# A change to a kernel

A Trainium2 kernel in Tile for eight cores. Each change is traced through the code before it is run; then its result is given, and at the end why.

## The inputs

From the reference program:

~~~python
kernel_name = 'mk_flamingo_gated_d1_seqx_r8_f49a71'
~~~

The reference program's inputs, by name, type and shape, before any split over the cores:

~~~text
x: bfloat16 [32, 64, 128]
ctx_1024: bfloat16 [32, 64, 128]
g_xattn: bfloat16 [1]
g_ffn: bfloat16 [1]
L0_xattn_wq: bfloat16 [128, 128]
L0_xattn_bq: bfloat16 [128]
L0_xattn_wk: bfloat16 [128, 128]
L0_xattn_bk: bfloat16 [128]
L0_xattn_wv: bfloat16 [128, 128]
L0_xattn_bv: bfloat16 [128]
L0_xattn_wo: bfloat16 [128, 128]
L0_xattn_bo: bfloat16 [128]
L0_ffn_Wr: bfloat16 [128, 8]
L0_ffn_br: bfloat16 [8]
L0_ffn_Wg: bfloat16 [8, 128, 512]
L0_ffn_Wu: bfloat16 [8, 128, 512]
L0_ffn_Wd: bfloat16 [8, 512, 128]
~~~

## The kernel

This version passes the check below.

~~~python
from concourse import mybir
BF = mybir.dt.bfloat16
F32 = mybir.dt.float32
ALU = mybir.AluOpType
ACT = mybir.ActivationFunctionType
AX = mybir.AxisListType
ET = mybir.EngineType
E_ = 8
D = 128
H = 512
SCALE = 8 ** -0.5
NEG = -3.0e38
def input_shard_spec():
    mesh = ("core_a", "core_b", "hbm")
    return {"x": (mesh, None, None), "ctx_1024": (mesh, None, None)}
def kernel(tc, ins, outs):
    nc = tc.nc
    out = outs[0]
    V, S, G, T, SP = nc.vector, nc.scalar, nc.gpsimd, nc.tensor, nc.sync
    with tc.sbuf_pool(name="c", bufs=1) as cp, tc.sbuf_pool(name="h", bufs=3) as hp_, tc.psum_pool(
        name="big", bufs=4
    ) as pb, tc.psum_pool(name="pm", bufs=4) as pm, tc.manual_schedule(
        engines={ET.PE, ET.Activation, ET.DVE, ET.Pool}
    ):
        x_sb = cp.tile([128, 2, D], BF, name="x_sb")
        c_sb = cp.tile([128, 2, D], BF, name="c_sb")
        wq = cp.tile([128, D], BF, name="wq")
        wk = cp.tile([128, D], BF, name="wk")
        wv = cp.tile([128, D], BF, name="wv")
        wo = cp.tile([128, D], BF, name="wo")
        bqk = cp.tile([128, 2], BF, name="bqk")
        rows = cp.tile([1, 2, D], BF, name="rows")
        bc = cp.tile([128, 10], BF, name="bc")
        wr_sb = cp.tile([128, E_], BF, name="wr_sb")
        wg = cp.tile([128, E_, H], BF, name="wg")
        wu = cp.tile([128, E_, H], BF, name="wu")
        wd = cp.tile([128, E_, 4, D], BF, name="wd")
        S.preload_act_table_set("natural_log_exp_and_others")
        SP.dma_start(out=x_sb[:], in_=ins["x"].rearrange("(t s) q d -> (s q) t d", t=2))
        SP.dma_start(out=c_sb[:], in_=ins["ctx_1024"].rearrange("(t s) q d -> (s q) t d", t=2))
        SP.dma_start(out=wk[:], in_=ins["L0_xattn_wk"][:, :])
        SP.dma_start(out=wq[:], in_=ins["L0_xattn_wq"][:, :])
        SP.dma_start(out=bqk[:, 1:2], in_=ins["L0_xattn_bk"][:].unsqueeze(1))
        SP.dma_start(out=wv[:], in_=ins["L0_xattn_wv"][:, :])
        SP.dma_start(out=wo[:], in_=ins["L0_xattn_wo"][:, :])
        SP.dma_start(out=wr_sb[:], in_=ins["L0_ffn_Wr"][:, :])
        SP.dma_start(out=rows[0:1, 1, :], in_=ins["L0_xattn_bo"][:].unsqueeze(0))
        SP.dma_start(out=bc[:, 8:9], in_=ins["g_xattn"][:].unsqueeze(0).to_broadcast([128, 1]))
        SP.dma_start(out=bc[:, 9:10], in_=ins["g_ffn"][:].unsqueeze(0).to_broadcast([128, 1]))
        SP.dma_start(out=bc[:, 0:8], in_=ins["L0_ffn_br"][:].unsqueeze(0).to_broadcast([128, 8]))
        def load_w(which, e):
            s = slice(e, e + 2)
            if which == "d":
                SP.dma_start(out=wd[:, s, :, :], in_=ins["L0_ffn_Wd"][s].rearrange("e (p c) d -> p e c d", c=4))
            else:
                dst, src = (wg, "L0_ffn_Wg") if which == "g" else (wu, "L0_ffn_Wu")
                SP.dma_start(out=dst[:, s, :], in_=ins[src][s].rearrange("e d h -> d e h"))
        for w, e in (("g", 0), ("g", 2), ("u", 0), ("g", 4), ("g", 6), ("u", 2), ("d", 0), ("u", 4), ("d", 2), ("u", 6), ("d", 4), ("d", 6)):
            load_w(w, e)
        ident = cp.tile([128, 128], BF, name="ident")
        identf = cp.tile([128, 128], F32, name="identf")
        maskn = cp.tile([128, 64], BF, name="maskn")
        maskt = cp.tile([128, 64], BF, name="maskt")
        id64x = cp.tile([128, 64, 8], BF, name="id64x")
        kmask = cp.tile([128, 8], F32, name="kmask")
        kmx = cp.tile([128, 8, 64], BF, name="kmx")
        blk = cp.tile([128, 128], BF, name="blk")
        ones = cp.tile([1, 128], BF, name="ones")
        om = cp.tile([128, 128], BF, name="om")
        mhalf = cp.tile([128, 1], F32, name="mhalf")
        mone = cp.tile([128, 2], F32, name="mone")
        eps = cp.tile([128, 1], F32, name="eps")
        vx = cp.tile([128, 2, 16, 9], BF, name="vx")
        V.memset(ident[:], 1.0)
        V.memset(maskn[:], 0.0)
        V.memset(maskt[:], 0.0)
        V.memset(mhalf[:], -0.5)
        V.memset(mone[:], -1.0)
        V.memset(eps[:], 1e-5)
        V.memset(blk[:], 0.0)
        V.memset(blk[0:64, 0:64], 1.0)
        V.memset(blk[64:128, 64:128], 1.0)
        V.memset(ones[:], 1.0)
        V.memset(om[:], 1.0 / 128)
        V.memset(vx[:, :, :, 8], 1.0)
        G.affine_select(out=ident[:], in_=ident[:], pattern=[[-1, 128]], compare_op=ALU.is_equal, fill=0.0, base=0, channel_multiplier=1)
        for m, sg_ in ((maskn, 1), (maskt, -1)):
            for h in range(2):
                sl = slice(64 * h, 64 * h + 64)
                G.affine_select(out=m[sl, :], in_=m[sl, :], pattern=[[-sg_, 64]], compare_op=ALU.is_ge, fill=NEG, base=0, channel_multiplier=sg_)
        G.dma_start(out=bqk[:, 0:1], in_=ins["L0_xattn_bq"][:].unsqueeze(1))
        G.dma_start(out=rows[0:1, 0, :], in_=ins["L0_xattn_bv"][:].unsqueeze(0))
        V.tensor_tensor(
            out=id64x[:], in0=ident[:, 0:64].unsqueeze(2).to_broadcast([128, 64, 8]),
            in1=ident[:, 64:128].unsqueeze(2).to_broadcast([128, 64, 8]), op=ALU.add,
        )
        V.tensor_reduce(out=kmask[:], in_=ident[:].rearrange("p (r h j) -> p h r j", r=2, j=8), axis=AX.XY, op=ALU.max)
        V.tensor_copy(out=kmx[:], in_=kmask[:].unsqueeze(2).to_broadcast([128, 8, 64]))
        smat = {}
        stm = {}
        def score_bank(t, b):
            z = pb.tile([128, 8, 64], F32, name=f"s{t}{b}", tag="big")
            T.matmul(out=z[:], lhsT=ident[:], rhs=maskn[:].unsqueeze(1).to_broadcast([128, 8, 64]), start=True, stop=False, skip_group_check=True)
            smat[t, b] = z
        def score_t_bank(t, b):
            z = pb.tile([128, 64, 8], F32, name=f"st{t}{b}", tag="big")
            T.matmul(out=z[:], lhsT=ident[:], rhs=maskt[:].unsqueeze(2).to_broadcast([128, 64, 8]), start=True, stop=False, skip_group_check=True)
            stm[t, b] = z
        xn = cp.tile([128, 2, D], BF, name="xn")
        st = cp.tile([128, 2, 6], F32, name="st")
        mv = cp.tile([128, 2, 2], F32, name="mv")
        rs = cp.tile([128, 2, 1], F32, name="rs")
        wT = cp.tile([128, 4, 128], BF, name="wT")
        cT = cp.tile([128, 2, 128], BF, name="cT")
        xnT = cp.tile([128, 2, 128], BF, name="xnT")
        kb = cp.tile([128, 4, 64], BF, name="kb")
        kbig = cp.tile([128, 4, 8, 64], BF, name="kbig")
        qT = cp.tile([128, 2, 128], BF, name="qT")
        bqkf = cp.tile([128, 2], F32, name="bqkf")
        def ln_sum(t, src, st_, mv_):
            V.bn_stats(out=st_[:, t, :], in_=src)
            V.bn_aggr(out=mv_[:, t, :], in_=st_[:, t, :])
        def rstd_act(t, mv_, rs_):
            S.activation(out=rs_[:, t, :], in_=mv_[:, t, 1:2], func=ACT.Ln, bias=eps[:])
            S.activation(out=rs_[:, t, :], in_=rs_[:, t, :], func=ACT.Exp, scale=-0.5)
        def rstd_pool(t, mv_, rs_):
            V.tensor_scalar(out=rs_[:, t, :], in0=mv_[:, t, 1:2], scalar1=1e-5, scalar2=None, op0=ALU.add)
            G.tensor_tensor(out=rs_[:, t, :], in0=rs_[:, t, :], in1=mhalf[:], op=ALU.pow)
        def w_t(i, w):
            pw = pm.tile([128, 128], BF, name="pw", tag="m")
            T.transpose(out=pw[:], in_=w[:], identity=ident[:])
            if i == 1:
                V.tensor_copy(out=wT[:, i, :], in_=pw[:])
            else:
                S.copy(out=wT[:, i, :], in_=pw[:])
        def norm1(t):
            V.tensor_scalar(out=xn[:, t, :], in0=x_sb[:, t, :], scalar1=mv[:, t, 0:1], scalar2=rs[:, t, :], op0=ALU.subtract, op1=ALU.mult)
        def xn_trans(t):
            pxn = pm.tile([128, 128], BF, name="pxn", tag="m")
            T.transpose(out=pxn[:], in_=xn[:, t, :], identity=ident[:])
            if t == 0:
                V.tensor_copy(out=xnT[:, t, :], in_=pxn[:])
            else:
                S.copy(out=xnT[:, t, :], in_=pxn[:])
        def warm(n):
            pz = pm.tile([128, 512], F32, name="pz", tag="m")
            T.matmul(out=pz[:, 0:n], lhsT=ident[:], rhs=kmx[:].rearrange("p a b -> p (a b)")[:, 0:n], start=True, stop=True)
        def q_proj(t):
            pq = pm.tile([128, 128], F32, name="pq", tag="m")
            T.matmul(out=pq[:], lhsT=wT[:, 1, :], rhs=xnT[:, t, :], start=True, stop=True)
            S.activation(out=qT[:, t, :], in_=pq[:], func=ACT.Identity, bias=bqkf[:, 0:1], scale=SCALE)
        def k_bias(t):
            S.activation(out=kb[:, 2 * t : 2 * t + 2], in_=pk[:, 2 * t : 2 * t + 2], func=ACT.Identity, bias=bqkf[:, 1:2])
        def k_mask(eng, ss):
            n = ss.stop - ss.start
            eng.tensor_tensor(out=kbig[:, ss], in0=kb[:, ss].unsqueeze(2).to_broadcast([128, n, 8, 64]), in1=kmx[:].unsqueeze(1).to_broadcast([128, n, 8, 64]), op=ALU.mult)
        def scores(t, b):
            r = slice(64 * b, 64 * b + 64)
            for s2 in range(2):
                T.matmul(
                    out=smat[t, b][64 * s2 : 64 * s2 + 64], lhsT=qT[r, t, 64 * s2 : 64 * s2 + 64],
                    rhs=kbig[r, 2 * t + s2, :, :], start=False, stop=True, skip_group_check=True,
                )
        def scores_t(t, b):
            r = slice(64 * b, 64 * b + 64)
            for hs in range(8):
                for s2 in range(2):
                    T.matmul(
                        out=stm[t, b][64 * s2 : 64 * s2 + 64, :, hs], lhsT=kbig[r, 2 * t + s2, hs, :],
                        rhs=qT[r, t, 64 * s2 : 64 * s2 + 64], start=False, stop=False, skip_group_check=True,
                    )
        score_bank(0, 0)
        score_bank(0, 1)
        score_t_bank(0, 0)
        score_t_bank(0, 1)
        ln_sum(0, x_sb[:, 0, :], st, mv)
        rstd_act(0, mv, rs)
        ln_sum(1, x_sb[:, 1, :], st, mv)
        pc = pm.tile([128, 2, 128], BF, name="pc", tag="m")
        for t in range(2):
            T.transpose(out=pc[:, t, :], in_=c_sb[:, t, :], identity=ident[:])
        V.tensor_copy(out=cT[:], in_=pc[:])
        w_t(0, wk)
        norm1(0)
        warm(384)
        pwq = pm.tile([128, 128], BF, name="pwq", tag="m")
        T.transpose(out=pwq[:], in_=wq[:], identity=ident[:])
        pk = pm.tile([128, 4, 64], F32, name="pk", tag="m")
        T.matmul(out=pk[:], lhsT=wT[:, 0, :], rhs=cT[:].rearrange("p a (b c) -> p (a b) c", c=64), start=True, stop=True)
        V.tensor_copy(out=bqkf[:, 1:2], in_=bqk[:, 1:2])
        xn_trans(0)
        k_bias(0)
        k_bias(1)
        V.tensor_copy(out=wT[:, 1, :], in_=pwq[:])
        warm(256)
        G.tensor_scalar(out=bqkf[:, 0:1], in0=bqk[:, 0:1], scalar1=SCALE, scalar2=None, op0=ALU.mult)
        rstd_pool(1, mv, rs)
        k_mask(V, slice(0, 2))
        q_proj(0)
        k_mask(G, slice(3, 4))
        norm1(1)
        scores(0, 0)
        scores(0, 1)
        k_mask(V, slice(2, 3))
        xn_trans(1)
        nmx = cp.tile([128, 2, 2, 8], BF, name="nmx")
        pT = {}
        dgs = {}
        def row_max(t, b):
            V.tensor_reduce(out=nmx[:, t, b, :], in_=smat[t, b][:], axis=AX.X, op=ALU.max, negate=True)
        def max_diag(t, b):
            dgs[t, b] = dg = hp_.tile([128, 64, 8], BF, name="dg")
            V.tensor_tensor(out=dg[:], in0=id64x[:], in1=nmx[:, t, b, :].unsqueeze(1).to_broadcast([128, 64, 8]), op=ALU.mult)
        def sub_exp(t, b):
            T.matmul(out=stm[t, b][:], lhsT=blk[:], rhs=dgs[t, b][:], start=False, stop=True, skip_group_check=True)
            p = cp.tile([128, 8, 64], BF, name=f"p{t}{b}")
            S.activation(out=p[:], in_=stm[t, b][:].rearrange("p a c -> p c a"), func=ACT.Exp)
            pT[t, b] = p
        pos = {}
        def attend(t, b):
            if b == 0:
                pos[t] = pm.tile([128, 16, 9], F32, name="po", tag="m")
            for hs in range(8):
                for s2 in range(2):
                    r = slice(64 * s2, 64 * s2 + 64)
                    T.matmul(out=pos[t][r, 8 * b + hs, :], lhsT=pT[t, b][r, hs, :], rhs=vx[r, t, 8 * b + hs, :], start=True, stop=True)
        x1 = cp.tile([128, 2, D], F32, name="x1")
        wrc = cp.tile([128, E_], F32, name="wrc")
        ri = cp.tile([128, 2, 16, 1], F32, name="ri")
        on = cp.tile([128, 2, 128], BF, name="on")
        oT = cp.tile([128, 2, 128], BF, name="oT")
        st2 = cp.tile([128, 2, 6], F32, name="st2")
        mv2 = cp.tile([128, 2, 2], F32, name="mv2")
        rs2 = cp.tile([128, 2, 1], F32, name="rs2")
        xn2 = cp.tile([128, 2, D], BF, name="xn2")
        xn2T = cp.tile([128, 2, 128], BF, name="xn2T")
        x1T = cp.tile([128, 2, 128], F32, name="x1T")
        xsT = cp.tile([128, 2, E_, 128], BF, name="xsT")
        lg = cp.tile([128, 2, E_], F32, name="lg")
        m8 = cp.tile([128, 2, 8], F32, name="m8")
        ex = cp.tile([128, 2, E_], F32, name="ex")
        sm = cp.tile([128, 2, 1], F32, name="sm")
        gt = cp.tile([128, 2, E_], BF, name="gt")
        def o_recip(t):
            V.reciprocal(out=ri[:, t], in_=pos[t][:, :, 8:9])
        def o_norm(t):
            V.tensor_tensor(out=on[:, t, :].rearrange("p (h c) -> p h c", c=8), in0=pos[t][:, :, 0:8], in1=ri[:, t].to_broadcast([128, 16, 8]), op=ALU.mult)
        def o_trans(t):
            pot = pm.tile([128, 128], BF, name="pot", tag="m")
            T.transpose(out=pot[:], in_=on[:, t, :], identity=ident[:])
            if t == 0:
                V.tensor_copy(out=oT[:, t, :], in_=pot[:])
            else:
                S.copy(out=oT[:, t, :], in_=pot[:])
        pas = {}
        def o_bias(t):
            pas[t] = pm.tile([128, 128], F32, name="pa", tag="m")
            T.matmul(out=pas[t][:], lhsT=ones[0:1, :], rhs=rows[0:1, 1, :], start=True, stop=False)
        def o_proj(t):
            T.matmul(out=pas[t][:], lhsT=oT[:, t, :], rhs=wT[:, 3, :], start=False, stop=True)
        def add_attn(t):
            pa = pas[t]
            V.scalar_tensor_tensor(out=x1[:, t, :], in0=pa[:], scalar=tg[:, 0:1], in1=x_sb[:, t, :], op0=ALU.mult, op1=ALU.add)
        def x1_trans(t):
            px1 = pm.tile([128, 128], F32, name="px1", tag="m")
            T.transpose(out=px1[:], in_=x1[:, t, :], identity=identf[:])
            S.copy(out=x1T[:, t, :], in_=px1[:])
        def norm2(t):
            V.tensor_scalar(out=xn2[:, t, :], in0=x1[:, t, :], scalar1=mv2[:, t, 0:1], scalar2=rs2[:, t, :], op0=ALU.subtract, op1=ALU.mult)
        def xn2_trans(t):
            pn2 = pm.tile([128, 128], BF, name="pn2", tag="m")
            T.transpose(out=pn2[:], in_=xn2[:, t, :], identity=ident[:])
            if t == 0:
                V.tensor_copy(out=xn2T[:, t, :], in_=pn2[:])
            else:
                S.copy(out=xn2T[:, t, :], in_=pn2[:])
        prs = {}
        mk = cp.tile([128, 2, E_], F32, name="mk")
        def logits(t):
            prs[t] = pr = pm.tile([128, E_], F32, name="pr", tag="m")
            T.matmul(out=pr[:], lhsT=x1T[:, t, :], rhs=wrc[:], start=True, stop=True)
        def route_l(t):
            V.scalar_tensor_tensor(out=lg[:, t, :], in0=prs[t][:], scalar=rs2[:, t, :], in1=bc[:, 0:8], op0=ALU.mult, op1=ALU.add)
        def route_m(t):
            V.max(out=m8[:, t, :], in_=lg[:, t, :])
            V.tensor_scalar(out=sm[:, t, :], in0=m8[:, t, 0:1], scalar1=m8[:, t, 1:2], scalar2=-0.5, op0=ALU.add, op1=ALU.mult)
            S.activation(out=ex[:, t, :], in_=lg[:, t, :], func=ACT.Tanh, bias=sm[:, t, :])
            V.tensor_scalar(out=mk[:, t, :], in0=lg[:, t, :], scalar1=m8[:, t, 1:2], scalar2=tg[:, 2:3], op0=ALU.is_ge, op1=ALU.mult)
        def route_g(t):
            V.scalar_tensor_tensor(out=gt[:, t, :], in0=ex[:, t, :], scalar=1.0, in1=mk[:, t, :], op0=ALU.add, op1=ALU.mult)
        def gates(t, e0, n):
            es = slice(e0, e0 + n)
            pg = pm.tile([128, 4, 128], F32, name="pg", tag="m")
            for e in range(n):
                T.matmul(out=pg[:, e, :], lhsT=gt[:, t, e0 + e : e0 + e + 1].to_broadcast([128, 128]), rhs=ident[:], start=True, stop=True)
            xb = xn2T[:, t, :].unsqueeze(1).to_broadcast([128, n, 128])
            if t == 0 and e0 < 4:
                V.tensor_tensor(out=xsT[:, t, es, :], in0=pg[:, 0:n], in1=xb, op=ALU.mult)
            else:
                gb = hp_.tile([128, 4, 128], BF, name="gb")
                S.copy(out=gb[:, 0:n], in_=pg[:, 0:n])
                G.tensor_tensor(out=xsT[:, t, es, :], in0=gb[:, 0:n], in1=xb, op=ALU.mult)
        sgs = {}
        hhs = {}
        pys = {}
        every = [cp.tile([128, 8, D], BF, name=f"every{t}") for t in range(2)]
        mine = [cp.tile([128, D], BF, name=f"mine{t}") for t in range(2)]
        def gate_proj(t, e):
            wge = wg[:, e, :].rearrange("p (m c) -> p c m", c=4)
            g = pb.tile([128, 4, 128], F32, name="g", tag="big")
            for c in range(4):
                T.matmul(out=g[:, c, :], lhsT=wge[:, c, :], rhs=xn2T[:, t, :], start=True, stop=True)
            sg = hp_.tile([128, 4, 128], BF, name="sg", bufs=8)
            S.activation(out=sg[:], in_=g[:], func=ACT.Silu)
            sgs[t, e] = sg
        def up_mul(t, e):
            hh = hp_.tile([128, 4, 128], BF, name="hh")
            V.tensor_tensor(out=hh[:], in0=sgs[t, e][:], in1=us[t, e][:], op=ALU.mult)
            hhs[t, e] = hh
        us = {}
        def up_proj(t, e):
            wue = wu[:, e, :].rearrange("p (m c) -> p c m", c=4)
            u = pb.tile([128, 4, 128], F32, name="u", tag="big")
            for c in range(4):
                T.matmul(out=u[:, c, :], lhsT=wue[:, c, :], rhs=xsT[:, t, e, :], start=True, stop=True)
            us[t, e] = u
        def down_proj(t, e):
            if e == 0:
                pys[t] = pm.tile([128, D], F32, name="py", tag="m")
            for c in range(4):
                T.matmul(out=pys[t][:], lhsT=hhs[t, e][:, c, :], rhs=wd[:, e, c, :], start=e == 0 and c == 0, stop=e == E_ - 1 and c == 3)
        row_max(0, 0)
        scores_t(0, 0)
        scores_t(0, 1)
        max_diag(0, 0)
        q_proj(1)
        w_t(2, wv)
        w_t(3, wo)
        score_bank(1, 0)
        sub_exp(0, 0)
        tg = cp.tile([128, 3], F32, name="tg")
        row_max(0, 1)
        max_diag(0, 1)
        scores(1, 0)
        pv = pm.tile([128, 2, 128], F32, name="pv", tag="m")
        T.matmul(out=pv[:], lhsT=ones[0:1, :], rhs=rows[0:1, 0:1, :].to_broadcast([1, 2, 128]), start=True, stop=False, skip_group_check=True)
        for t in range(2):
            T.matmul(out=pv[:, t, :], lhsT=cT[:, t, :], rhs=wT[:, 2, :], start=False, stop=t == 1, skip_group_check=True)
        score_bank(1, 1)
        S.copy(out=vx[:, :, :, 0:8], in_=pv[:].rearrange("p t (a c) -> p t a c", c=8))
        S.activation(out=tg[:, 0:2], in_=bc[:, 8:10], func=ACT.Exp, scale=2.0)
        G.tensor_scalar(out=tg[:, 0:2], in0=tg[:, 0:2], scalar1=1.0, scalar2=None, op0=ALU.add)
        G.tensor_tensor(out=tg[:, 0:2], in0=tg[:, 0:2], in1=mone[:], op=ALU.pow)
        G.tensor_scalar(out=tg[:, 0:2], in0=tg[:, 0:2], scalar1=-2.0, scalar2=1.0, op0=ALU.mult, op1=ALU.add)
        G.tensor_scalar(out=tg[:, 2:3], in0=tg[:, 1:2], scalar1=0.5, scalar2=None, op0=ALU.mult)
        sub_exp(0, 1)
        attend(0, 0)
        scores(1, 1)
        row_max(1, 0)
        max_diag(1, 0)
        score_t_bank(1, 0)
        o_bias(0)
        attend(0, 1)
        scores_t(1, 0)
        row_max(1, 1)
        o_recip(0)
        sub_exp(1, 0)
        score_t_bank(1, 1)
        o_norm(0)
        max_diag(1, 1)
        o_trans(0)
        scores_t(1, 1)
        V.tensor_copy(out=identf[:], in_=ident[:])
        o_proj(0)
        sub_exp(1, 1)
        add_attn(0)
        pwr = pm.tile([128, E_], F32, name="pwr", tag="m")
        T.matmul(out=pwr[:], lhsT=om[:], rhs=wr_sb[:], start=True, stop=True)
        S.preload_act_table_set("silu_and_others")
        attend(1, 0)
        x1_trans(0)
        ln_sum(0, x1[:, 0, :], st2, mv2)
        rstd_pool(0, mv2, rs2)
        V.tensor_sub(out=wrc[:], in0=wr_sb[:], in1=pwr[:])
        attend(1, 1)
        warm(512)
        logits(0)
        warm(512)
        warm(512)
        o_recip(1)
        route_l(0)
        norm2(0)
        route_m(0)
        xn2_trans(0)
        warm(512)
        gate_proj(0, 0)
        route_g(0)
        gate_proj(0, 1)
        gates(0, 0, 2)
        gate_proj(0, 2)
        gates(0, 2, 2)
        o_norm(1)
        up_proj(0, 0)
        gate_proj(0, 3)
        up_mul(0, 0)
        up_proj(0, 1)
        o_bias(1)
        o_trans(1)
        gates(0, 4, 4)
        up_mul(0, 1)
        gate_proj(0, 4)
        down_proj(0, 0)
        up_proj(0, 2)
        o_proj(1)
        add_attn(1)
        up_mul(0, 2)
        ln_sum(1, x1[:, 1, :], st2, mv2)
        gate_proj(0, 5)
        down_proj(0, 1)
        up_proj(0, 3)
        x1_trans(1)
        rstd_pool(1, mv2, rs2)
        up_mul(0, 3)
        gate_proj(0, 6)
        down_proj(0, 2)
        up_proj(0, 4)
        logits(1)
        up_mul(0, 4)
        route_l(1)
        norm2(1)
        gate_proj(0, 7)
        down_proj(0, 3)
        up_proj(0, 5)
        xn2_trans(1)
        up_mul(0, 5)
        route_m(1)
        down_proj(0, 4)
        up_proj(0, 6)
        up_mul(0, 6)
        route_g(1)
        gate_proj(1, 0)
        down_proj(0, 5)
        up_proj(0, 7)
        gates(1, 0, 4)
        up_mul(0, 7)
        gate_proj(1, 1)
        down_proj(0, 6)
        gates(1, 4, 4)
        gate_proj(1, 2)
        up_proj(1, 0)
        up_mul(1, 0)
        units = [(t, e) for t in range(2) for e in range(E_)]
        with tc.collective(replica_groups=[list(range(8))], shared_outs=[e[:] for e in every], sems=2) as cc:
            def finish(t):
                V.tensor_tensor(out=mine[t][:], in0=pys[t][:], in1=x1[:, t, :], op=ALU.add)
                cc.remote_dma_broadcast_einops(every[t][:], mine[t][:], remote_sem=cc.sems[t], repeat="R p f -> S p R f")
            for n in range(7, 12):
                gate_proj(*units[n + 4])
                up_proj(*units[n + 2])
                up_mul(*units[n + 2])
                down_proj(*units[n])
                if n == 7:
                    finish(0)
            up_proj(1, 6)
            up_mul(1, 6)
            up_proj(1, 7)
            up_mul(1, 7)
            for n in range(12, 16):
                down_proj(*units[n])
            finish(1)
            for t in range(2):
                cc.wait_inc(cc.sems[t], 16, acquire=[every[t][:]])
        ov = out.rearrange("(r t s) q d -> t (s q) r d", r=8, t=2)
        for t in range(2):
            SP.dma_start(out=ov[t], in_=every[t][:])
~~~

## The check

Each version is built for the chip and then run in the instruction-level simulator with its race detector on. The run must end, and the outputs must be finite and agree with the reference within bounds. A version can fail by a data race, a semaphore race, a deadlock, NaN or inf, wrong values, a read of memory that it has not written, or a refusal by the build. The simulator fills memory that was never written with NaN and refuses most reads of bytes that still belong to an earlier tile. Tile gives a tile its slot at its first write; tiles of one tag take their slots in the order in which the code first writes them, while other ready work may be reordered; a deadlock over slots is found when the kernel is built.

## Change 1, to the kernel above

~~~diff
--- before.py
+++ after.py
@@ -248,10 +248,7 @@
         def o_trans(t):
             pot = pm.tile([128, 128], BF, name="pot", tag="m")
             T.transpose(out=pot[:], in_=on[:, t, :], identity=ident[:])
-            if t == 0:
-                V.tensor_copy(out=oT[:, t, :], in_=pot[:])
-            else:
-                S.copy(out=oT[:, t, :], in_=pot[:])
+            V.tensor_copy(out=oT[:, t, :], in_=pot[:])
         pas = {}
         def o_bias(t):
             pas[t] = pm.tile([128, 128], F32, name="pa", tag="m")
@@ -264,7 +261,10 @@
         def x1_trans(t):
             px1 = pm.tile([128, 128], F32, name="px1", tag="m")
             T.transpose(out=px1[:], in_=x1[:, t, :], identity=identf[:])
-            S.copy(out=x1T[:, t, :], in_=px1[:])
+            if t == 0:
+                V.tensor_copy(out=x1T[:, t, :], in_=px1[:])
+            else:
+                S.copy(out=x1T[:, t, :], in_=px1[:])
         def norm2(t):
             V.tensor_scalar(out=xn2[:, t, :], in0=x1[:, t, :], scalar1=mv2[:, t, 0:1], scalar2=rs2[:, t, :], op0=ALU.subtract, op1=ALU.mult)
         def xn2_trans(t):
@@ -303,7 +303,7 @@
         sgs = {}
         hhs = {}
         pys = {}
-        every = [cp.tile([128, 8, D], BF, name=f"every{t}") for t in range(2)]
+        every = [cp.tile([64, 8, 2, D], BF, name=f"every{t}") for t in range(2)]
         mine = [cp.tile([128, D], BF, name=f"mine{t}") for t in range(2)]
         def gate_proj(t, e):
             wge = wg[:, e, :].rearrange("p (m c) -> p c m", c=4)
@@ -376,84 +376,84 @@
         add_attn(0)
         pwr = pm.tile([128, E_], F32, name="pwr", tag="m")
         T.matmul(out=pwr[:], lhsT=om[:], rhs=wr_sb[:], start=True, stop=True)
+        attend(1, 0)
+        V.tensor_sub(out=wrc[:], in0=wr_sb[:], in1=pwr[:])
+        warm(256)
+        ln_sum(0, x1[:, 0, :], st2, mv2)
+        x1_trans(0)
+        rstd_act(0, mv2, rs2)
         S.preload_act_table_set("silu_and_others")
-        attend(1, 0)
-        x1_trans(0)
-        ln_sum(0, x1[:, 0, :], st2, mv2)
-        rstd_pool(0, mv2, rs2)
-        V.tensor_sub(out=wrc[:], in0=wr_sb[:], in1=pwr[:])
         attend(1, 1)
-        warm(512)
+        warm(256)
+        o_recip(1)
         logits(0)
         warm(512)
-        warm(512)
-        o_recip(1)
         route_l(0)
         norm2(0)
+        o_norm(1)
         route_m(0)
         xn2_trans(0)
+        o_bias(1)
+        o_trans(1)
         warm(512)
         gate_proj(0, 0)
         route_g(0)
+        o_proj(1)
         gate_proj(0, 1)
+        add_attn(1)
         gates(0, 0, 2)
+        ln_sum(1, x1[:, 1, :], st2, mv2)
         gate_proj(0, 2)
         gates(0, 2, 2)
-        o_norm(1)
+        x1_trans(1)
+        rstd_pool(1, mv2, rs2)
         up_proj(0, 0)
+        up_mul(0, 0)
         gate_proj(0, 3)
-        up_mul(0, 0)
         up_proj(0, 1)
-        o_bias(1)
-        o_trans(1)
+        up_mul(0, 1)
+        logits(1)
+        route_l(1)
+        norm2(1)
         gates(0, 4, 4)
-        up_mul(0, 1)
         gate_proj(0, 4)
         down_proj(0, 0)
         up_proj(0, 2)
-        o_proj(1)
-        add_attn(1)
         up_mul(0, 2)
-        ln_sum(1, x1[:, 1, :], st2, mv2)
+        xn2_trans(1)
+        route_m(1)
         gate_proj(0, 5)
         down_proj(0, 1)
         up_proj(0, 3)
-        x1_trans(1)
-        rstd_pool(1, mv2, rs2)
         up_mul(0, 3)
+        route_g(1)
         gate_proj(0, 6)
         down_proj(0, 2)
         up_proj(0, 4)
-        logits(1)
         up_mul(0, 4)
-        route_l(1)
-        norm2(1)
+        gates(1, 0, 4)
         gate_proj(0, 7)
         down_proj(0, 3)
         up_proj(0, 5)
-        xn2_trans(1)
         up_mul(0, 5)
-        route_m(1)
+        gates(1, 4, 4)
+        gate_proj(1, 0)
         down_proj(0, 4)
         up_proj(0, 6)
         up_mul(0, 6)
-        route_g(1)
-        gate_proj(1, 0)
+        gate_proj(1, 1)
         down_proj(0, 5)
         up_proj(0, 7)
-        gates(1, 0, 4)
         up_mul(0, 7)
-        gate_proj(1, 1)
+        gate_proj(1, 2)
         down_proj(0, 6)
-        gates(1, 4, 4)
-        gate_proj(1, 2)
         up_proj(1, 0)
         up_mul(1, 0)
         units = [(t, e) for t in range(2) for e in range(E_)]
         with tc.collective(replica_groups=[list(range(8))], shared_outs=[e[:] for e in every], sems=2) as cc:
             def finish(t):
                 V.tensor_tensor(out=mine[t][:], in0=pys[t][:], in1=x1[:, t, :], op=ALU.add)
-                cc.remote_dma_broadcast_einops(every[t][:], mine[t][:], remote_sem=cc.sems[t], repeat="R p f -> S p R f")
+                cc.remote_dma_broadcast_einops(every[t][:], mine[t][:].rearrange("(a b) f -> a b f", b=2), remote_sem=cc.sems[t], repeat="R a b f -> S a R b f")
             for n in range(7, 12):
                 gate_proj(*units[n + 4])
                 up_proj(*units[n + 2])
@@ -470,6 +470,6 @@
             finish(1)
             for t in range(2):
                 cc.wait_inc(cc.sems[t], 16, acquire=[every[t][:]])
-        ov = out.rearrange("(r t s) q d -> t (s q) r d", r=8, t=2)
+        ov = out.rearrange("(r t s) (a b) d -> t (s a) r (b d)", r=8, t=2, b=2)
         for t in range(2):
-            SP.dma_start(out=ov[t], in_=every[t][:])
+            SP.dma_start(out=ov[t], in_=every[t][:].rearrange("p r b d -> p r (b d)"))
~~~

### Trace

1. Hunks, in order.
 - `o_trans`: the `oT` copy is always on V (PSUM tag "m" to SBUF).
 - `x1_trans`: the t=0 copy to `x1T` moves from S to V.
 - `every`: [128, 8, D] becomes [64, 8, 2, D], two tiles in pool "c".
 - Body: `rstd_act(0, mv2, rs2)` replaces `rstd_pool(0, ...)`, ahead of the Silu preload. Warms change from 512, 512, 512, 512 to 256, 256, 512, 512. The t=1 chain moves earlier, which touches tags "m", "big", "hh", "gb", "sg".
 - `finish`: the source becomes `(a b) f -> a b f`, with repeat `R a b f -> S a R b f`.
 - Output: `ov` and the `every` view are regrouped to 64 partitions of 256-element runs.

2. Engine legality of the moved copies. `V.tensor_copy(out=oT..., in_=pot[:])` and `V.tensor_copy(out=x1T..., in_=px1[:])` each read one PSUM tensor and write SBUF, which VectorE may do. `identf` is written by V after `scores_t(1, 1)`, before `add_attn(0)`, so the transpose's identity exists. Closed.

3. Is the activation table right for `rstd_act(0)`? ACT order is the Exp of `sub_exp(1, 1)`, then Ln and Exp on `mv2`/`rs2`, then `S.preload_act_table_set("silu_and_others")`, then Tanh of `route_m(0)`, then Silu. The Trainium skill names `natural_log_exp_and_others` as holding both exp and ln, and Ln/Exp precede the switch. `eps` is memset at the start. `ln_sum(0, ...)` writes `mv2` before. t=1 uses `rstd_pool`, so no Ln comes after the switch. Closed.

4. Tag "m", four slots. Is it a fixed ring? The old text wrote pwr, po1, px1, pz, pr0, then another pz. With a strict ring that pz would want po1's slot, freed by `o_norm(1)`, which stood in DVE order behind work needing later PE output. The old text passes, so slots come from whichever is free, and an unread pz frees itself after its matmul. Live counts are the right test.

5. Live "m" tiles after the change, along PE order:
 - `attend(1, 0)`: po1; pa0 and pwr are still live until `add_attn(0)` and `tensor_sub`. `warm(256)` takes a fourth if needed. DVE reaches `add_attn(0)`, sub, `ln_sum(0)` without later PE work.
 - `x1_trans(0)`: px1 takes a slot freed by pa0 or pz; V copies it.
 - `attend(1, 1)` writes po1 again; warm; `logits(0)` takes pr0: live po1, pr0. DVE runs `o_recip(1)`, `route_l(0)`, `norm2(0)`, `o_norm(1)`: po1 and pr0 are freed.
 - pn2, pa1, pot1: three live, with po1 a possible fourth. `o_trans(1)` needs `on`, from `o_norm(1)`, which on DVE stands ahead of the `xn2T` and `oT` copies, so po1 goes first. No cycle.
 - The following warm takes a slot after po1 or pn2 is released.

6. Does the DVE queue stop before something PE needs? DVE goes `route_m(0)`, xn2T copy, oT copy, `route_g(0)`, `add_attn(1)`, xsT for experts 0-1, `ln_sum(1)`, xsT for 2-3, the `tensor_scalar` of `rstd_pool(1)`, `up_mul(0, 0)`. `add_attn(1)` waits for `o_proj(1)`. PE has it after `gate_proj(0, 0)`, which needs `xn2T` and a "big" slot. The gates matmul follows `o_proj(1)` on PE, so its xsT multiply follows `add_attn(1)` without a reversal. Closed.

7. `logits(1)` sits after `up_proj(0, 1)`. It reads `x1T[:, 1]`, copied on ACT after Silu (0, 2); that copy waits for `x1_trans(1)`, which PE issues before `up_proj(0, 0)`. V's `route_l(1)` follows `up_mul(0, 1)`. `rs2[:, 1]` comes from Pool, whose pow precedes its `gates(0, 4, 4)` multiply. No engine waits on its own later entry.

8. "big", four slots: g00, g01, g02, u00, g03, u01, g04, u02. Each g is freed by Silu, each u by its `up_mul`, now directly after `up_proj`. g03 needs g00 freed; ACT reaches that with only PE work already issued. Middle trip: g07, u05, g10, u06, g11, u07, g12. Last: `up_proj(1, 7)`, `up_mul(1, 7)`. Closed.

9. SBUF rings. "gb" is used three times in all (0,4), (1,0), (1,4), equal to bufs=3. "hh": `up_mul(0, 3)` needs (0,0) released by `down_proj(0, 0)`, which PE issues before `up_proj(0, 3)`. "sg" has at most three tiles ahead of `up_mul(1, 0)`, limit 8. `gates(1, 0, 4)` reads `gt` from `route_g(1)` and `xn2T[:, 1]`, both earlier. "m" then holds py0, pg and one more at most. `pys[1]` begins at n=8, after `finish(0)` at n=7. Closed.

10. Space: each `every` goes from 2048 to 4096 bytes per partition, 4 KiB more in total; the growth is small.

11. Index arithmetic of the exchange. Row p = 64s + q, with q = 2a' + b, so p = 2(32s + a') + b, and a = 32s + a' runs over 64. `every[a, R, b, f]` matches `S a R b f`. In DRAM, (s a) has s step 64·128 = 8192 = 32·256, so it merges, and (b d) is one run of 256. a=0, b=1: row 1; a=31, b=1: row 63; a=32, b=0: row 64, which is s=1, q=0; a=63, b=1: row 127. The values land right if the access is taken as written.

12. Is the source legal? `mine[t][:].rearrange("(a b) f -> a b f", b=2)` has dim 0 stepping two partitions and dim 1 stepping one. The Trainium skill's DMA page warns that an SBUF-side pattern whose non-leading dim steps whole partitions builds but mis-addresses, since the DGE takes the partition from dim 0 only. If this call hands that pattern unchanged to a DGE, b=1 would read past `mine` in the same partition: wrong values or unwritten bytes. How `remote_dma_broadcast_einops` cuts the pattern is not printed; it takes an einops expression and could cut by partition. The doubt cannot be closed from the lines.

13. Semaphores: `cc.wait_inc(cc.sems[t], 16, ...)` is unchanged, one broadcast per t. The number 16 fitted the old shape; no printed line ties it to the partition count. `acquire=[every[t][:]]` covers the new tile, and the SP store reads after it. The store's `p r b d -> p r (b d)` merges free dims only.

14. Weighing: the schedule moves close, with no slot cycle and no unwritten read. The one remaining risk is step 12, possible rather than certain, with wrong values or a refusal next in line. The riskiest new access is that `mine` view; step 11's arithmetic closes its values provided the partition split is honoured. The forecast is a narrow pass.

Verdict before the run: it passes the check (chance of passing: 60 in 100).

### Result

The version was refused by the build.

~~~text
AssertionError: an SBUF operand that walks partition rows in a dim other than its first is built with AP.rearrange_multi_partition, not passed as a plain AP: AP(tensor=Tile(name='mine0_276', shape=VecI64([128, 128]), dtype=dt.bfloat16, base_partition=0, manual_sbuf_range=None, manual_base_name=None, donated_from=None), offset=0, ap=[[256, 64], [128, 2], [1, 128]], const_val=None, runtime_checks=(), dep_tracking_offset=None)
~~~

## Trying a fix

Step 12 doubted this view. In the message's `mine0_276`, `[256, 64]` steps two 128-element rows and `[128, 2]` steps one, outside dim 0. The plain `rearrange` in `finish` serves both `t`; the repair must supply the same order through `rearrange_multi_partition`, which the message names.

~~~diff
--- before.py
+++ after.py
@@ -454,5 +454,5 @@
             def finish(t):
                 V.tensor_tensor(out=mine[t][:], in0=pys[t][:], in1=x1[:, t, :], op=ALU.add)
-                cc.remote_dma_broadcast_einops(every[t][:], mine[t][:].rearrange("(a b) f -> a b f", b=2), remote_sem=cc.sems[t], repeat="R a b f -> S a R b f")
+                cc.remote_dma_broadcast_einops(every[t][:], mine[t][:].rearrange_multi_partition("(a b) f -> a b f", b=2), remote_sem=cc.sems[t], repeat="R a b f -> S a R b f")
             for n in range(7, 12):
                 gate_proj(*units[n + 4])
~~~

The named builder declares the partition walk, and the element order stays the one that step 11 checked, so the assertion should go. The new risk is its signature, taken to match `rearrange`, and whether the broadcast accepts such a source. The count of 16 is unchanged, since each of eight senders still adds 2 per push. A slot deadlock in the moved schedule could have been hidden by this refusal. A pass is somewhat more likely than not. Chance of passing: 62 in 100.

The patched version passed the check.

The run confirms that the assertion is met, that the guessed signature of `rearrange_multi_partition` fits and that the broadcast accepts the source with the count still 16; the patched version was not run on a chip. The patch cures the fault for the check and gives up nothing of the change. The check passed the moved schedule as a whole, and no hunk of it was tested alone.

## Why change 1 failed

The message states the deciding rule: a walk over partition rows outside the first dim has to be declared by the builder that it names, not passed as a plain AP. The Trainium skill's DMA page warns of the same form: the DGE takes the partition from dim 0 only and applies later steps inside that partition's row. Before the change, `finish` sent the plain `mine[t][:]`, whose only partition walk is dim 0.

On a chip. The build refuses this version, so no program exists and nothing reaches a chip.

The trace in hindsight. Step 12 reached the place and quoted the right operand and rule, then set it aside: "could cut by partition. The doubt cannot be closed from the lines." Step 14 made it "possible rather than certain" and forecast a pass. Nothing printed supported the hope that the call splits a plain pattern. The step and count list follows from the [128, D] shape, and the skill's warning names the form `(k p) f -> p k f`. Step 12 named only wrong values or unwritten bytes; a refusal appears first in step 14. The assertion's wording and the method `rearrange_multi_partition` were not printed before the run, but the warning against the form was.

The patched version keeps step 11's mapping and step 13's count of 16, and both passed with it. Step 9's counts hold in code order: `gates` with t=0 and e0=0 or 2 takes the V branch, so "gb" is used three times, and "sg" before `up_mul(1, 0)` peaks at three, because `up_mul(0, 7)` stands before `gate_proj(1, 2)`.

To carry over. When a change splits the partition axis of an SBUF operand of a DMA or broadcast with a plain `rearrange`, write out the [step, count] list: a later dim stepping a whole row breaks the DMA page's dim-0 rule, and an unseen lowering is no ground to excuse it.
